# A change to a kernel

A Trainium2 kernel in Tile for eight cores. Each change is traced through the code before it is run; then its result is given, and at the end why.

## The inputs

From the reference program:

~~~python
kernel_name = 'mk_decoder_preln_d1_seqx_r8_6ad89b'
~~~

The reference program's inputs, by name, type and shape, before any split over the cores:

~~~text
x: bfloat16 [16, 128, 256]
ctx_2048: bfloat16 [16, 128, 256]
L0_attn_q_a_w: bfloat16 [256, 192]
L0_attn_q_a_ln_w: bfloat16 [192]
L0_attn_q_b_w: bfloat16 [192, 6144]
L0_attn_kv_a_w: bfloat16 [256, 128]
L0_attn_kv_a_ln_w: bfloat16 [64]
L0_attn_kv_b_w: bfloat16 [64, 8192]
L0_attn_o_w: bfloat16 [4096, 256]
L0_xattn_time_decay: bfloat16 [256]
L0_xattn_time_first: bfloat16 [256]
L0_ffn_Wr: bfloat16 [256, 8]
L0_ffn_Wg: bfloat16 [8, 256, 176]
L0_ffn_Wu: bfloat16 [8, 256, 176]
L0_ffn_Wd: bfloat16 [8, 176, 256]
L0_ffn_Sg: bfloat16 [256, 704]
L0_ffn_Su: bfloat16 [256, 704]
L0_ffn_Sd: bfloat16 [704, 256]
L0_ffn_Wsg: bfloat16 [256, 1]
~~~

## The kernel

This version passes the check below.

~~~python
import numpy as np
import ml_dtypes
from concourse import mybir
import concourse.bass as bass
F32 = mybir.dt.float32
BF16 = mybir.dt.bfloat16
ACT = mybir.ActivationFunctionType
ALU = mybir.AluOpType
AX = mybir.AxisListType
GROUPS = [list(range(8))]
NEG = -1.0e30
A8 = ("core_a", "core_b", "hbm")
def input_shard_spec():
    return {
        "x": (A8, None, None),
        "ctx_2048": (A8, None, None),
        "L0_attn_q_b_w": (None, A8),
        "L0_attn_kv_b_w": (None, A8),
        "L0_attn_o_w": (A8, None),
    }
def _tables():
    t = np.arange(128, dtype=np.float64)
    inv = 1.0 / 10000.0 ** (np.arange(0, 64, 2, dtype=np.float64) / 64)
    ang = t[:, None] * inv[None, :]
    cos, sin = np.cos(ang), np.sin(ang)
    f32 = np.concatenate([np.eye(128), cos, cos, -sin, sin], axis=1).astype(np.float32)
    bf = np.concatenate([np.eye(128), np.tile(cos.T, (4, 1)), np.tile(sin.T, (4, 1))], axis=1)
    sel = np.zeros((9, 17 * 128))
    for f in range(1408):
        sel[f // 176, f] = 0.5
    sel[8, 1408:2112] = 0.5
    return f32, bf.astype(ml_dtypes.bfloat16), sel.astype(ml_dtypes.bfloat16)
def kernel(tc, ins, outs):
    nc = tc.nc
    out = outs[0]
    g = lambda n: ins["L0_" + n][tuple(slice(None) for _ in ins["L0_" + n].shape)]
    tabf_np, tabb_np, sel_np = _tables()
    tabf_d = nc.inline_tensor(tabf_np, name="tabf")
    tabb_d = nc.inline_tensor(tabb_np, name="tabb")
    sel_d = nc.inline_tensor(sel_np, name="seltab")
    with (
        tc.sbuf_pool(name="w", bufs=1) as W,
        tc.sbuf_pool(name="s1", bufs=1) as S1,
        tc.sbuf_pool(name="s2", bufs=2) as S2,
        tc.sbuf_pool(name="s3", bufs=3) as S3,
        tc.sbuf_pool(name="s4", bufs=4) as S4,
        tc.psum_pool(name="psc", bufs=4) as PSC,
        tc.psum_pool(name="ppt", bufs=1) as PPT,
        tc.psum_pool(name="ppo", bufs=1) as PPO,
        tc.psum_pool(name="pmm", bufs=2) as PMM,
    ):
        def mmt(shape, dt=F32):
            return PMM.tile(shape, dt, tag="mm", name="mm")
        def sct(shape, dt=F32):
            return PSC.tile(shape, dt, tag="sc", name="sc")
        allR = W.tile([128, 8, 2, 4, 64], BF16, name="allR")
        allL = W.tile([128, 8, 2, 4, 64], BF16, name="allL")
        allV = W.tile([128, 8, 2, 256], BF16, name="allV")
        qaT = W.tile([128, 2, 2, 128], BF16, name="qaT")
        nc.vector.memset(allR[96:128], 0.0)
        nc.gpsimd.memset(allL[96:128, 0:4], 0.0)
        nc.vector.memset(allL[96:128, 4:8], 0.0)
        nc.vector.memset(qaT[96:128], 0.0)
        mhalf = W.tile([128, 4], F32, name="mhalf")
        nc.gpsimd.memset(mhalf[:], -0.5)
        one4 = W.tile([128, 4], F32, name="one4")
        nc.gpsimd.memset(one4[:], 1.0)
        warm_ = W.tile([128, 4], F32, name="warmpow")
        nc.gpsimd.tensor_tensor(out=warm_[:], in0=one4[:], in1=mhalf[:], op=ALU.pow)
        with tc.block(schedule_with_timeline_sim=True):
            qb = W.tile([96, 2, 768], BF16, name="qb")
            kvb = W.tile([64, 4, 256], BF16, name="kvb")
            ow = W.tile([128, 4, 256], BF16, name="ow")
            tabb = W.tile([128, 384], BF16, name="tabb")
            tabf = W.tile([128, 256], F32, name="tabf")
            xs = W.tile([128, 2, 256], BF16, name="xs")
            wa = W.tile([128, 2, 320], BF16, name="wa")
            nc.sync.dma_start(out=xs[:], in_=ins["x"][:, :, :].rearrange("b t c -> t b c"))
            nc.scalar.dma_start(out=tabb[:], in_=tabb_d[:, :])
            nc.sync.dma_start(out=qb[:], in_=g("attn_q_b_w").rearrange("(k p) n -> p k n", p=96))
            nc.scalar.dma_start(out=kvb[:], in_=g("attn_kv_b_w").rearrange("r (h n) -> r h n", h=4))
            nc.sync.dma_start(out=wa[:, :, 0:192], in_=g("attn_q_a_w").rearrange("(p k) n -> p k n", k=2))
            nc.scalar.dma_start(out=wa[:, :, 192:320], in_=g("attn_kv_a_w").rearrange("(p k) n -> p k n", k=2))
            nc.scalar.dma_start(out=ow[:], in_=g("attn_o_w").rearrange("(h p) n -> p h n", p=128))
            nc.sync.dma_start(out=tabf[:], in_=tabf_d[:, :])
            qln = W.tile([96, 2], BF16, name="qln")
            nc.sync.dma_start(out=qln[:], in_=g("attn_q_a_ln_w").rearrange("(k p) -> p k", p=96), allow_slow_non_contiguous=True)
            kln = W.tile([128, 64], BF16, name="kln")
            nc.sync.dma_start(out=kln[:], in_=g("attn_kv_a_ln_w").unsqueeze(0).to_broadcast([128, 64]))
            cx = W.tile([128, 2, 256], BF16, name="cx")
            nc.sync.dma_start(out=cx[:], in_=ins["ctx_2048"][:, :, :].rearrange("b t c -> t b c"))
            tdb = W.tile([128, 2, 2], BF16, name="tdb")
            nc.sync.dma_start(out=tdb[:, 0, :], in_=g("xattn_time_decay").rearrange("(p k) -> p k", k=2))
            nc.sync.dma_start(out=tdb[:, 1, :], in_=g("xattn_time_first").rearrange("(p k) -> p k", k=2))
            wr = W.tile([128, 2, 9], BF16, name="wr")
            nc.sync.dma_start(out=wr[:, :, 0:8], in_=g("ffn_Wr").rearrange("(p k) n -> p k n", k=2), allow_slow_non_contiguous=True)
            nc.sync.dma_start(out=wr[:, :, 8:9], in_=g("ffn_Wsg").rearrange("(p k) n -> p k n", k=2), allow_slow_non_contiguous=True)
            sel = W.tile([128, 17, 128], BF16, name="sel")
            wg = W.tile([128, 2, 2176], BF16, name="wg")
            wu = W.tile([128, 2, 2176], BF16, name="wu")
            wd = W.tile([128, 17, 256], BF16, name="wd")
            def load_ffn(after):
                ds = []
                for (dst, rt, sh) in ((wg, "ffn_Wg", "ffn_Sg"), (wu, "ffn_Wu", "ffn_Su")):
                    for k in range(2):
                        ds.append(nc.sync.dma_start(
                            out=dst[:, k, 0:1408].rearrange("p (e f) -> p e f", e=8),
                            in_=g(rt).rearrange("e (p k) f -> k p e f", k=2)[k],
                        ))
                    ds.append(nc.sync.dma_start(out=dst[:, :, 1408:2112], in_=g(sh).rearrange("(p k) f -> p k f", k=2)))
                ds.append(nc.sync.dma_start(out=wd[:, 0:11, :], in_=g("ffn_Wd").rearrange("e f n -> (e f) n").rearrange("(j p) n -> p j n", p=128)))
                ds.append(nc.sync.dma_start(out=wd[:, 11:16, :], in_=g("ffn_Sd")[0:640, :].rearrange("(j p) n -> p j n", p=128)))
                ds.append(nc.sync.dma_start(out=wd[0:64, 16, :], in_=g("ffn_Sd")[640:704, :]))
                for d in ds:
                    tc.add_manual_dep(d.ins, after.ins.name, mybir.DependencyInfo(mybir.DependencyClass.Sync, mybir.DependencyReason.DATA), reason="weights after the exchange")
            identb = tabb[:, 0:128]
            cosT = tabb[:, 128:256]
            sinT = tabb[:, 256:384]
            identf = tabf[:, 0:128]
            cosK = tabf[:, 128:192]
            sinK = tabf[:, 192:256]
            def after(inst, dep):
                tc.add_manual_dep(inst.ins, dep.ins.name, mybir.DependencyInfo(mybir.DependencyClass.NoSync, mybir.DependencyReason.DATA), reason="order")
            def rsq(dst, src, eps, n, nm):
                tmp = S1.tile([128, 4], F32, name="rsqtmp" + nm)
                nc.gpsimd.tensor_scalar(out=tmp[:, 0:n], in0=src, scalar1=eps, scalar2=None, op0=ALU.add)
                return nc.gpsimd.tensor_tensor(out=dst, in0=tmp[:, 0:n], in1=mhalf[:, 0:n], op=ALU.pow)
            mvs = {nm: W.tile([128, 2], F32, name="mv_" + nm) for nm in ("x0", "x1", "f0", "f1")}
            rss = {nm: W.tile([128, 1], F32, name="rs_" + nm) for nm in ("x0", "x1", "f0", "f1")}
            def layernorm(src, dst, nm):
                st = S1.tile([128, 6], F32, name="st_" + nm)
                nc.vector.bn_stats(out=st[:], in_=src)
                mv = mvs[nm]
                nc.vector.bn_aggr(out=mv[:], in_=st[:])
                rs = rss[nm]
                rsq(rs[:], mv[:, 1:2], 1e-5, 1, nm)
                if nm[1] == "1":
                    return lambda: nc.vector.tensor_scalar(out=dst, in0=src, scalar1=mv[:, 0:1], scalar2=rs[:], op0=ALU.subtract, op1=ALU.mult)
                nmr = S1.tile([128, 1], F32, name="nmr_" + nm)
                nc.gpsimd.tensor_scalar(out=nmr[:], in0=mv[:, 0:1], scalar1=rs[:], scalar2=-1.0, op0=ALU.mult, op1=ALU.mult)
                return lambda: nc.scalar.activation(dst, src, ACT.Identity, scale=rs[:], bias=nmr[:])
            def warm(src, n):
                pw_ = PPO.tile([128, 256], F32, tag="po", name="po")
                for _ in range(n):
                    nc.tensor.matmul(pw_[:], lhsT=identb, rhs=src, start=True, stop=True)
            CK = W.tile([128, 2, 65], BF16, name="CK")
            nc.gpsimd.memset(CK[:, :, 64:65], 1.0)
            KT = W.tile([128, 2, 3, 128], BF16, name="KT")
            vT = W.tile([128, 2, 2, 128], F32, name="vT")
            qlnf = W.tile([96, 2], F32, name="qlnf")
            kd = W.tile([128, 2, 3, 2, 64], BF16, name="kdA")
            sc = W.tile([128, 2, 2], F32, name="sclA")
            ss = W.tile([128, 2, 2], F32, name="ssA")
            pqs = [None, None]
            def make_k(b):
                pq = pqs[b]
                r1 = S2.tile([128, 64], F32, name="r1")
                r2 = S2.tile([128, 64], F32, name="r2")
                rs = rsA[b][:]
                nc.vector.scalar_tensor_tensor(out=r1[:], in0=pq[:, 64:128], scalar=rs, in1=cosK, op0=ALU.mult, op1=ALU.mult)
                nc.vector.scalar_tensor_tensor(out=r2[:, 0:32], in0=pq[:, 96:128], scalar=rs, in1=sinK[:, 0:32], op0=ALU.mult, op1=ALU.mult)
                nc.vector.scalar_tensor_tensor(out=r2[:, 32:64], in0=pq[:, 64:96], scalar=rs, in1=sinK[:, 32:64], op0=ALU.mult, op1=ALU.mult)
                nc.vector.tensor_tensor(out=kd[:, b, 1, 0, :], in0=r1[:], in1=r2[:], op=ALU.add)
                nc.vector.tensor_copy(kd[:, b, 2, 0, 0:32], kd[:, b, 1, 0, 32:64])
                nc.vector.tensor_scalar(out=kd[:, b, 2, 0, 32:64], in0=kd[:, b, 1, 0, 0:32], scalar1=-1.0, scalar2=None, op0=ALU.mult)
                nc.vector.scalar_tensor_tensor(out=kd[:, b, 0, 0, :], in0=pq[:, 0:64], scalar=sc[:, b, 1:2], in1=kln[:], op0=ALU.mult, op1=ALU.mult)
                nc.vector.tensor_copy(kd[:, b, :, 1, :], kd[:, b, :, 0, :])
                cp = nc.gpsimd.tensor_copy(CK[:, b, 0:64], kd[:, b, 0, 0, :])
                pt = PPT.tile([128, 3, 128], BF16, tag="pt", name="pt")
                for j in range(3):
                    nc.tensor.transpose(pt[:, j, :], kd[:, b, j, :, :].rearrange("p a d -> p (a d)"), identb)
                return nc.vector.tensor_copy(KT[:, b, :, :], pt[:]), cp
            mineR = W.tile([96, 2, 4, 64], BF16, name="mineR")
            mineL = W.tile([96, 2, 4, 64], BF16, name="mineL")
            mineV = W.tile([128, 2, 256], BF16, name="mineV")
            qT = W.tile([128, 4, 2, 96], BF16, name="qT")
            kvT = W.tile([128, 2, 4, 64], BF16, name="kvT")
            qb4 = qb[:].rearrange("p k (h n) -> p k h n", h=4)
            xn = [W.tile([128, 256], BF16, name="xnA%d" % b) for b in range(2)]
            xnT = [W.tile([128, 2, 128], BF16, name="xnT%d" % b) for b in range(2)]
            stA = [W.tile([128, 6], F32, name="stA%d" % b) for b in range(2)]
            mvA = [W.tile([128, 2], F32, name="mvA%d" % b) for b in range(2)]
            rsA = [W.tile([128, 1], F32, name="rsA%d" % b) for b in range(2)]
            qa = [W.tile([128, 192], BF16, name="qaA%d" % b) for b in range(2)]
            def ln_stats(b):
                nc.vector.bn_stats(out=stA[b][:], in_=xs[:, b, :])
                nc.vector.bn_aggr(out=mvA[b][:], in_=stA[b][:])
            epsv = [W.tile([128, 1], F32, name="epsv%d" % b) for b in range(2)]
            kvf = W.tile([128, 128], F32, name="kvf")
            def center(b):
                nc.vector.tensor_scalar(out=xn[b][:], in0=xs[:, b, :], scalar1=mvA[b][:, 0:1], scalar2=None, op0=ALU.subtract)
            def scales(b):
                nc.gpsimd.tensor_scalar(out=epsv[b][:], in0=mvA[b][:, 1:2], scalar1=1e-6, scalar2=1e-11, op0=ALU.mult, op1=ALU.add)
                rsq(rsA[b][:], mvA[b][:, 1:2], 1e-5, 1, "A%d" % b)
            def x_transpose(b):
                pt = sct([128, 2, 128], BF16)
                for k in range(2):
                    nc.tensor.transpose(pt[:, k, :], xn[b][:, k::2], identb)
                nc.vector.tensor_copy(xnT[b][:], pt[:])
            def qkv(b):
                pq_ = sct([128, 320])
                for k in range(2):
                    nc.tensor.matmul(pq_[:], lhsT=xnT[b][:, k, :], rhs=wa[:, k, :], start=(k == 0), stop=(k == 1))
                return pq_
            def squares(b, pq_):
                junk = S2.tile([128, 192], BF16, name="junk")
                nc.scalar.activation(junk[:], pq_[:, 0:192], ACT.Square, scale=192.0 ** -0.5, accum_out=ss[:, b, 0:1])
                junk = S2.tile([128, 192], BF16, name="junk")
                nc.scalar.activation(junk[:, 0:64], pq_[:, 192:256], ACT.Square, scale=0.125, accum_out=ss[:, b, 1:2])
                rsq(sc[:, b, :], ss[:, b, :], epsv[b][:], 2, "B%d" % b)
            def q_scale(b, pq_):
                nc.scalar.activation(qa[b][:], pq_[:, 0:192], ACT.Copy, scale=sc[:, b, 0:1])
            def q_transpose(b):
                ptq = sct([96, 2, 128], BF16)
                for k in range(2):
                    nc.tensor.transpose(ptq[:, k, :], qa[b][:, 96 * k:96 * k + 96], identb)
                nc.scalar.activation(qaT[0:96, 0, b, :], ptq[:, 0, :], ACT.Copy, scale=qlnf[:, 0:1])
                return nc.vector.tensor_scalar(out=qaT[0:96, 1, b, :], in0=ptq[:, 1, :], scalar1=qlnf[:, 1:2], scalar2=None, op0=ALU.mult)
            EARLY = {mybir.EngineType.PE, mybir.EngineType.Activation, mybir.EngineType.DVE, mybir.EngineType.Pool}
            with tc.manual_schedule(engines=EARLY), tc.collective(replica_groups=GROUPS, shared_outs=[allR[0:96], allL[0:96], allV[:]], sems=3) as cc:
                sems = cc.sems
                def share(dst, src, p, sem):
                    return cc.remote_dma_broadcast_einops(
                        dst.rearrange("p r %s -> p r (%s)" % (p, p)), src[:].rearrange("p %s -> p (%s)" % (p, p)),
                        remote_sem=sem, repeat="R p f -> S p R f")
                ln_stats(0)
                nc.vector.tensor_copy(mineR[:], qb4[:, :, :, 128:192])
                center(0)
                psq = sct([128, 4, 2, 96], BF16)
                for h in range(4):
                    for k in range(2):
                        nc.tensor.transpose(psq[:, h, k, :], qb[:, k, h * 192:h * 192 + 128], identb[0:96, 0:96])
                iR = share(allR[0:96], mineR, "k h n", sems[0])
                x_transpose(0)
                scales(0)
                ln_stats(1)
                nc.vector.tensor_copy(qT[:], psq[:])
                psk = sct([128, 2, 4, 64], BF16)
                for h in range(4):
                    for v in range(2):
                        nc.tensor.transpose(psk[:, v, h, :], kvb[:, h, v * 128:v * 128 + 128], identb[0:64, 0:64])
                pq0 = qkv(0)
                nc.vector.tensor_copy(kvT[:], psk[:])
                squares(0, pq0)
                pw = mmt([96, 2, 4, 64])
                for h in range(4):
                    for k in range(2):
                        nc.tensor.matmul(pw[:, k, h, :], lhsT=qT[:, h, k, :], rhs=kvT[:, 0, h, :], start=True, stop=True)
                center(1)
                nc.vector.tensor_copy(mineL[:], pw[:])
                iL = share(allL[0:96], mineL, "k h n", sems[1])
                x_transpose(1)
                nc.vector.tensor_scalar(out=qlnf[:], in0=qln[:], scalar1=192.0 ** -0.5, scalar2=None, op0=ALU.mult)
                q_scale(0, pq0)
                pv = mmt([128, 2, 256])
                for h in range(4):
                    r0 = 64 * (h % 2)
                    nc.tensor.matmul(pv[r0:r0 + 64, h // 2, :], lhsT=kvT[:, 1, h, :], rhs=ow[:, h, :], start=True, stop=True)
                pq1 = qkv(1)
                q_transpose(0)
                nc.vector.tensor_copy(mineV[:], pv[:])
                iV = share(allV[:], mineV, "k n", sems[2])
                scales(1)
                squares(1, pq1)
                q_scale(1, pq1)
                nc.scalar.copy(kvf[:], pq1[:, 192:320])
                pqs[0] = pq0[:, 192:320]
                pqs[1] = kvf[:]
                for (dst, sem, inc) in zip((allR[0:96], allL[0:96], allV[:]), sems, (iR, iL, iV)):
                    cc.wait_inc(sem, inc, acquire=[dst])
            Qlat = W.tile([128, 2, 16, 128], BF16, name="Qlat")
            Qc = W.tile([128, 2, 16, 128], BF16, name="Qc")
            Qs = W.tile([128, 2, 16, 128], BF16, name="Qs")
            RC = W.tile([128, 2, 32], F32, name="RC")
            def proj(dst, src, b, gi):
                for i in range(4):
                    R, hp = 2 * gi + i // 2, i % 2
                    for k in range(2):
                        nc.tensor.matmul(
                            dst[:, i, :], lhsT=src[:, R, k, 2 * hp:2 * hp + 2, :].rearrange("p h n -> p (h n)"), rhs=qaT[:, k, b, :],
                            start=(k == 0), stop=(k == 1))
            def prj(b, gi):
                pX = sct([128, 4, 128])
                proj(pX, allR, b, gi)
                if gi % 2 or b:
                    src = S2.tile([128, 4, 128], BF16, name="X")
                    nc.scalar.copy(src[:], pX[:])
                else:
                    src = pX
                for (dst, tab) in ((Qc, cosT), (Qs, sinT)):
                    nc.vector.tensor_tensor(
                        out=dst[:, b, 4 * gi:4 * gi + 4, :], in0=src[:], in1=tab.unsqueeze(1).to_broadcast([128, 4, 128]), op=ALU.mult)
                pL = mmt([128, 4, 128])
                proj(pL, allL, b, gi)
                nc.scalar.copy(Qlat[:, b, 4 * gi:4 * gi + 4, :], pL[:])
            oT = W.tile([128, 2, 16, 128], BF16, name="oT")
            PTs, ons = {}, {}
            def scores(b, gi):
                sps = [sct([128, 4, 128]) for _ in range(2)]
                for j, Qx in enumerate((Qlat, Qc, Qs)):
                    for par in range(2):
                        r0 = 64 * par
                        nc.tensor.matmul(sps[par][:], lhsT=KT[r0:r0 + 64, b, j, :], rhs=Qx[r0:r0 + 64, b, 4 * gi:4 * gi + 4, :],
                                         start=(j == 0), stop=(j == 2))
                for par in range(2):
                    PT = S4.tile([128, 4, 128], BF16, name="PT")
                    nc.scalar.activation(PT[:], sps[par][:], ACT.Exp)
                    nc.gpsimd.affine_select(out=PT[:], in_=PT[:], pattern=[[0, 4], [1, 128]], base=0, channel_multiplier=-1, compare_op=ALU.is_ge, fill=0.0)
                    PTs[b, gi, par] = PT
            def pv_(b, gi):
                on = S3.tile([128, 4, 2, 64], BF16, name="on")
                ons[b, gi] = on
                for par in range(2):
                    PT = PTs[b, gi, par]
                    po = mmt([128, 4, 65])
                    for i in range(4):
                        nc.tensor.matmul(po[:, i, :], lhsT=PT[:, i, :], rhs=CK[:, b, :], start=True, stop=True)
                    rc = RC[:, b, gi * 8 + par * 4:gi * 8 + par * 4 + 4]
                    nc.vector.reciprocal(rc, po[:, :, 64])
                    nc.vector.tensor_tensor(out=on[:, :, par, :], in0=po[:, :, 0:64], in1=rc.unsqueeze(2).to_broadcast([128, 4, 64]), op=ALU.mult)
            def otr(b, gi):
                on = ons[b, gi]
                pt = PPT.tile([128, 4, 128], BF16, tag="pt", name="pt")
                for i in range(4):
                    nc.tensor.transpose(pt[:, i, :], on[:, i, :, :].rearrange("p a d -> p (a d)"), identb)
                if b == 0:
                    nc.vector.tensor_copy(oT[:, b, 4 * gi:4 * gi + 4, :], pt[:])
                else:
                    nc.scalar.copy(oT[:, b, 4 * gi:4 * gi + 4, :], pt[:])
            prj(0, 0)
            anchor_k, anchor_p = make_k(0)
            prj(0, 1)
            xn2T = W.tile([128, 2, 2, 128], BF16, name="xn2T")
            x2 = W.tile([128, 2, 256], F32, name="x2")
            CT = W.tile([128, 2, 128], BF16, name="CT")
            x1s = [W.tile([128, 256], F32, name="x1_%d" % b) for b in range(2)]
            kns = [W.tile([128, 256], F32, name="kn_%d" % b) for b in range(2)]
            Ds = [W.tile([128, 4, 2, 128], F32, name="D_%d" % b) for b in range(2)]
            nm_b = lambda b, n: n + str(b)
            scan = {n + str(b): W.tile([128, 2, 129], F32, name=n + "_%d" % b) for n in ("PP", "AA", "BB") for b in range(2)}
            def to(p, label="S"):
                while next(p) != label:
                    pass
            def post(b):
                def bnk(shape, dt=F32):
                    if b == 0:
                        return PPO.tile(shape, dt, tag="po", name="po")
                    return PPT.tile(shape, dt, tag="pt", name="pt")
                pp = bnk([128, 256])
                for pr in range(16):
                    nc.tensor.matmul(pp[:], lhsT=oT[:, b, pr, :], rhs=allV[:, pr // 2, pr % 2, :], start=(pr == 0), stop=(pr == 15))
                x1, kn, D = x1s[b], kns[b], Ds[b]
                nc.vector.tensor_tensor(out=x1[:], in0=pp[:], in1=xs[:, b, :], op=ALU.add)
                apply = layernorm(x1[:], kn[:], "x%d" % b)
                if b == 1:
                    yield "S"
                apply()
                if b == 0:
                    yield "S"
                else:
                    yield "q"
                pk = bnk([128, 2, 128])
                for k in range(2):
                    nc.tensor.transpose(pk[:, k, :], kn[:, k::2], identf)
                kT = S1.tile([128, 2, 128], F32, name="kT_%d" % b)
                nc.scalar.copy(kT[:], pk[:])
                PP = scan[nm_b(b, "PP")]
                AA = scan[nm_b(b, "AA")]
                BB = scan[nm_b(b, "BB")]
                for k in range(2):
                    nc.vector.tensor_tensor_scan(out=PP[:, k, 1:129], data0=wdec[:, k:k + 1].to_broadcast([128, 128]), data1=pk[:, k, :], initial=-1e38, op0=ALU.add, op1=ALU.max)
                Q = S1.tile([128, 2, 128], F32, name="Q_%d" % b)
                prev, cur = PP[:, :, 0:128], PP[:, :, 1:129]
                for k in range(2):
                    nc.vector.scalar_tensor_tensor(out=D[:, 0, k, :], in0=PP[:, k, 0:128], scalar=wdec[:, k:k + 1], in1=PP[:, k, 1:129], op0=ALU.add, op1=ALU.subtract)
                nc.gpsimd.tensor_tensor(out=D[:, 1], in0=kT[:], in1=cur, op=ALU.subtract)
                for k in range(2):
                    nc.vector.scalar_tensor_tensor(out=Q[:, k, :], in0=PP[:, k, 0:128], scalar=tdf[:, 1, k:k + 1], in1=kT[:, k, :], op0=ALU.subtract, op1=ALU.subtract)
                nc.vector.tensor_scalar(out=D[:, 2], in0=Q[:], scalar1=0.0, scalar2=None, op0=ALU.min)
                nc.vector.tensor_scalar(out=D[:, 3], in0=Q[:], scalar1=-1.0, scalar2=0.0, op0=ALU.mult, op1=ALU.min)
                yield "S"
                E = S1.tile([128, 4, 2, 128], F32, name="E_%d" % b)
                nc.scalar.activation(E[:, 0:2], D[:, 0:2], ACT.Exp)
                yield "e"
                nc.scalar.activation(E[:, 2:4], D[:, 2:4], ACT.Exp)
                AV = S1.tile([128, 2, 128], F32, name="AV_%d" % b)
                nc.gpsimd.tensor_tensor(out=AV[:], in0=E[:, 1], in1=vT[:, b], op=ALU.mult)
                n1 = D[:, 0]
                n2 = D[:, 1]
                d1 = D[:, 2]
                for k in range(2):
                    nc.vector.tensor_tensor_scan(out=BB[:, k, 1:129], data0=E[:, 0, k, :], data1=E[:, 1, k, :], initial=0.0, op0=ALU.mult, op1=ALU.add)
                yield "a"
                nc.gpsimd.tensor_tensor(out=n2, in0=E[:, 3], in1=vT[:, b], op=ALU.mult)
                nc.vector.tensor_tensor(out=d1, in0=E[:, 2], in1=BB[:, :, 0:128], op=ALU.mult)
                nc.vector.tensor_tensor(out=d1, in0=d1, in1=E[:, 3], op=ALU.add)
                yield "b"
                for k in range(2):
                    nc.vector.tensor_tensor_scan(out=AA[:, k, 1:129], data0=E[:, 0, k, :], data1=AV[:, k, :], initial=0.0, op0=ALU.mult, op1=ALU.add)
                nc.gpsimd.tensor_tensor(out=n1, in0=E[:, 2], in1=AA[:, :, 0:128], op=ALU.mult)
                nc.gpsimd.tensor_tensor(out=n1, in0=n1, in1=n2, op=ALU.add)
                y = D[:, 3]
                yield "m"
                for k in range(2):
                    nc.vector.reciprocal(d1[:, k], d1[:, k])
                yield "c"
                nc.vector.tensor_tensor(out=y, in0=n1, in1=d1, op=ALU.mult)
                yield "S"
                py = bnk([128, 128, 2])
                for k in range(2):
                    nc.tensor.transpose(py[:, :, k], y[:, k, :], identf)
                nc.vector.tensor_tensor(out=x2[:, b, :], in0=py.rearrange("p c k -> p (c k)"), in1=x1[:], op=ALU.add)
                xn2 = S1.tile([128, 256], F32, name="xn2_%d" % b)
                apply = layernorm(x2[:, b, :], xn2, "f%d" % b)
                yield "a"
                apply()
                yield "p"
                pt = bnk([128, 2, 128])
                for k in range(2):
                    nc.tensor.transpose(pt[:, k, :], xn2[:, k::2], identf)
                xf = S1.tile([128, 2, 128], F32, name="xf_%d" % b)
                if b == 0:
                    nc.scalar.copy(xf[:], pt[:])
                    nc.gpsimd.tensor_copy(xn2T[:, :, b, :], xf[:])
                else:
                    nc.vector.tensor_copy(xn2T[:, :, b, :], pt[:])
                    nc.scalar.copy(xf[:], pt[:])
                yield "b"
                pr_ = bnk([128, 9])
                for k in range(2):
                    nc.tensor.matmul(pr_[:], lhsT=xf[:, k, :], rhs=wrf[:, k, :], start=(k == 0), stop=(k == 1))
                lg = pr_
                m8 = S1.tile([128, 8], F32, name="m8_%d" % b)
                nc.vector.max(out=m8[:], in_=lg[:, 0:8])
                C9 = C9s[b]
                nmx = S1.tile([128, 1], F32, name="nmx_%d" % b)
                nc.vector.tensor_scalar(out=nmx[:], in0=m8[:, 0:1], scalar1=-1.0, scalar2=None, op0=ALU.mult)
                yield "c"
                ex = S1.tile([128, 8], F32, name="ex_%d" % b)
                sm = S1.tile([128, 2], F32, name="sm_%d" % b)
                nc.scalar.activation(ex[:], lg[:, 0:8], ACT.Exp, bias=nmx[:], accum_out=sm[:, 0:1])
                nc.scalar.activation(sm[:, 1:2], lg[:, 8:9], ACT.Tanh, scale=0.5)
                nc.gpsimd.tensor_scalar(out=C9[:, 8:9], in0=sm[:, 1:2], scalar1=0.5, scalar2=0.5, op0=ALU.mult, op1=ALU.add)
                yield "d"
                msk = S1.tile([128, 8], F32, name="msk_%d" % b)
                nc.vector.tensor_scalar(out=msk[:], in0=lg[:, 0:8], scalar1=m8[:, 1:2], scalar2=None, op0=ALU.is_ge)
                rcp = S1.tile([128, 1], F32, name="rcp_%d" % b)
                nc.vector.reciprocal(rcp[:], sm[:, 0:1])
                nc.vector.scalar_tensor_tensor(out=C9[:, 0:8], in0=ex[:], scalar=rcp[:], in1=msk[:], op0=ALU.mult, op1=ALU.mult)
                yield "s"
                pt = bnk([128, 128], BF16)
                nc.tensor.transpose(pt[:], C9[:], identb)
                nc.scalar.copy(CT[:, b, :], pt[:])
                yield "S"
            def exact_attention(b):
                mask = Ds[b][:, 0, 0, :]
                nc.gpsimd.memset(mask, 0.0)
                nc.gpsimd.affine_select(out=mask, in_=mask, pattern=[[-1, 128]], base=0, channel_multiplier=1, compare_op=ALU.is_ge, fill=NEG)
                def bank():
                    if b == 0:
                        return PPO.tile([128, 4, 128], BF16, tag="po", name="po")
                    return PPT.tile([128, 4, 128], BF16, tag="pt", name="pt")
                with tc.For_i(0, 16, 4) as g4:
                    on = S3.tile([128, 4, 2, 64], BF16, name="on")
                    Qg = [S3.tile([128, 4, 128], BF16, name=n) for n in ("th", "gs", "cm")]
                    for (q, Qx) in zip(Qg, (Qlat, Qc, Qs)):
                        nc.vector.tensor_copy(q[:], Qx[:, b, bass.ds(g4, 4), :])
                    for par in range(2):
                        r0 = 64 * par
                        sq = sct([128, 4, 128])
                        for i in range(4):
                            for j in range(3):
                                nc.tensor.matmul(sq[:, i, :], lhsT=Qg[j][r0:r0 + 64, i, :],
                                                 rhs=KT[r0:r0 + 64, b, j, :], start=(j == 0), stop=(j == 2))
                        sm = S1.tile([128, 4, 2, 128], F32, name="E_%d" % b).rearrange("p a c t -> p (a c t)")[:, 0:512].rearrange("p (a t) -> p a t", a=4)
                        nc.vector.tensor_tensor(out=sm, in0=sq[:], in1=mask.unsqueeze(1).to_broadcast([128, 4, 128]), op=ALU.add)
                        mx = S1.tile([128, 4], F32, name="mx")
                        nc.vector.reduce_max(out=mx[:], in_=sm, axis=AX.X)
                        nc.vector.tensor_scalar(out=mx[:], in0=mx[:], scalar1=-1.0, scalar2=None, op0=ALU.mult)
                        P = S2.tile([128, 4, 128], BF16, name="X")
                        for i in range(4):
                            nc.scalar.activation(P[:, i, :], sm[:, i, :], ACT.Exp, bias=mx[:, i:i + 1])
                        pt = bank()
                        for i in range(4):
                            nc.tensor.transpose(pt[:, i, :], P[:, i, :], identb)
                        PT = S4.tile([128, 4, 128], BF16, name="PT")
                        nc.vector.tensor_copy(PT[:], pt[:])
                        po = mmt([128, 4, 65])
                        for i in range(4):
                            nc.tensor.matmul(po[:, i, :], lhsT=PT[:, i, :], rhs=CK[:, b, :], start=True, stop=True)
                        rc = S1.tile([128, 4], F32, name="mx")
                        nc.vector.reciprocal(rc[:], po[:, :, 64])
                        nc.vector.tensor_tensor(out=on[:, :, par, :], in0=po[:, :, 0:64], in1=rc[:].unsqueeze(2).to_broadcast([128, 4, 64]), op=ALU.mult)
                    pt = bank()
                    for i in range(4):
                        nc.tensor.transpose(pt[:, i, :], on[:, i, :, :].rearrange("p a d -> p (a d)"), identb)
                    nc.vector.tensor_copy(oT[:, b, bass.ds(g4, 4), :], pt[:])
            badi = W.tile([1, 1], mybir.dt.int32, name="badi")
            def sums_unsafe():
                fc = S1.tile([128, 2, 32], F32, name="fc")
                fl = S1.tile([128, 1], F32, name="fl")
                nc.vector.tensor_scalar(out=fc[:], in0=RC[:], scalar1=1e-20, scalar2=1e20, op0=ALU.max, op1=ALU.min)
                nc.vector.tensor_tensor(out=fc[:], in0=fc[:], in1=RC[:], op=ALU.not_equal)
                nc.vector.tensor_reduce(out=fl[:], in_=fc[:], axis=AX.XY, op=ALU.max)
                pf = mmt([1, 1])
                nc.tensor.matmul(pf[:], lhsT=fl[:], rhs=one4[:, 0:1], start=True, stop=True)
                nc.vector.tensor_copy(badi[:], pf[:])
            def redo_if(done):
                bad = nc.values_load(badi[0:1, 0:1], min_val=0, max_val=128)
                with tc.If(bad > 0):
                    for b in range(2):
                        exact_attention(b)
                        p = post(b)
                        for _ in range(done[b]):
                            to(p)
            hT = W.tile([128, 17, 2, 128], BF16, name="hT")
            fin = W.tile([128, 2, 256], BF16, name="fin")
            allO = [W.tile([128, 8, 256], BF16, name="allO%d" % b) for b in range(2)]
            class FFN:
                def __init__(self, b):
                    self.b, self.t, self.pd = b, {}, None
                def a(self, g):
                    b, m = self.b, min(4, 17 - 4 * g)
                    pg, pu = sct([128, 4, 128]), sct([128, 4, 128])
                    for (dst, w_) in ((pg, wg), (pu, wu)):
                        for i in range(m):
                            j = 4 * g + i
                            for k in range(2):
                                nc.tensor.matmul(dst[:, i, :], lhsT=w_[:, k, 128 * j:128 * j + 128], rhs=xn2T[:, k, b, :], start=(k == 0), stop=(k == 1))
                    th = S3.tile([128, 4, 128], BF16, name="th")
                    nc.scalar.activation(th[:, 0:m], pg[:, 0:m], ACT.Tanh, scale=0.5)
                    gs = S3.tile([128, 4, 128], BF16, name="gs")
                    nc.scalar.copy(gs[:, 0:m], pg[:, 0:m])
                    self.t[g] = dict(m=m, pu=pu, th=th, gs=gs)
                def c(self, g):
                    t = self.t[g]
                    m = t["m"]
                    t["gu"] = gu = S3.tile([128, 4, 128], BF16, name="gu")
                    nc.vector.scalar_tensor_tensor(out=gu[:, 0:m], in0=t["th"][:, 0:m], scalar=1.0, in1=t["pu"][:, 0:m], op0=ALU.add, op1=ALU.mult)
                    if self.b:
                        t["gc"] = gc = S3.tile([128, 4, 128], BF16, name="gc")
                        nc.vector.tensor_tensor(out=gc[:, 0:m], in0=t["gs"][:, 0:m], in1=gu[:, 0:m], op=ALU.mult)
                def q(self, g):
                    t = self.t[g]
                    m = t["m"]
                    pc = mmt([128, 4, 128])
                    for i in range(m):
                        nc.tensor.matmul(pc[:, i, :], lhsT=sel[:, 4 * g + i, :], rhs=CT[:, self.b, :], start=True, stop=True)
                    t["cm"] = cm = S3.tile([128, 4, 128], BF16, name="cm")
                    nc.scalar.copy(cm[:, 0:m], pc[:, 0:m])
                    if not self.b:
                        t["gc"] = gc = S3.tile([128, 4, 128], BF16, name="gc")
                        nc.gpsimd.tensor_tensor(out=gc[:, 0:m], in0=t["gs"][:, 0:m], in1=cm[:, 0:m], op=ALU.mult)
                def h(self, g):
                    t = self.t[g]
                    m = t["m"]
                    nc.vector.tensor_tensor(out=hT[:, 4 * g:4 * g + m, self.b, :], in0=t["gc"][:, 0:m], in1=t["cm" if self.b else "gu"][:, 0:m], op=ALU.mult)
                def d(self, g):
                    if self.pd is None:
                        self.pd = (PPT.tile([128, 256], F32, tag="pt", name="pt") if self.b else PPO.tile([128, 256], F32, tag="po", name="po"))
                    for j in range(4 * g, 4 * g + self.t[g]["m"]):
                        nc.tensor.matmul(self.pd[:], lhsT=hT[:, j, self.b, :], rhs=wd[:, j, :], start=(j == 0), stop=(j == 16))
                    if g == 4:
                        nc.vector.tensor_tensor(out=fin[:, self.b, :], in0=self.pd[:], in1=x2[:, self.b, :], op=ALU.add)
            def send(b):
                with tc.collective(replica_groups=GROUPS, shared_outs=[allO[b][:]], sems=1) as cc:
                    (so,) = cc.sems
                    io = cc.remote_dma_broadcast_einops(allO[b][:], fin[:, b, :], remote_sem=so, repeat="R p f -> S p R f")
                    cc.wait_inc(so, io, acquire=[allO[b][:]])
                nc.sync.dma_start(out=out[:, :, :].rearrange("(r b) t c -> b t r c", r=8)[b], in_=allO[b][:])
            def att(b, s):
                if s < 4:
                    scores(b, s)
                if s < 2:
                    prj(b, s + 2)
                if 0 <= s - 1 < 4:
                    pv_(b, s - 1)
                if 0 <= s - 2:
                    otr(b, s - 2)
            p0, p1 = post(0), post(1)
            att(0, 0)
            att(0, 1)
            q_transpose(1)
            anchor_k, anchor_p = make_k(1)
            load_ffn(anchor_k)
            att(0, 2)
            att(0, 3)
            att(0, 4)
            att(0, 5)
            pt = sct([128, 2, 2, 128], BF16)
            for b in range(2):
                for k in range(2):
                    nc.tensor.transpose(pt[:, b, k, :], cx[:, b, k::2], identb)
            nc.scalar.copy(vT[:], pt[:])
            after(nc.gpsimd.memset(sel[:], 0.0), anchor_p)
            nc.scalar.dma_start(out=sel[0:9], in_=sel_d[:, :].rearrange("e (j f) -> e j f", j=17))
            after(nc.gpsimd.memset(wg[:, :, 2112:2176], 0.0), anchor_p)
            after(nc.gpsimd.memset(wu[:, :, 2112:2176], 0.0), anchor_p)
            after(nc.gpsimd.memset(wd[64:128, 16, :], 0.0), anchor_p)
            tdf = W.tile([128, 2, 2], F32, name="tdf")
            after(nc.vector.tensor_copy(tdf[:], tdb[:]), anchor_k)
            wrf = W.tile([128, 2, 9], F32, name="wrf")
            after(nc.vector.tensor_copy(wrf[:], wr[:]), anchor_k)
            wdec = W.tile([128, 2], F32, name="wdec")
            nc.scalar.activation(wdec[:], tdf[:, 0, :], ACT.Exp)
            nc.vector.tensor_scalar(out=wdec[:], in0=wdec[:], scalar1=-1.0, scalar2=None, op0=ALU.mult)
            C9s = [W.tile([128, 128], BF16, name="C9_%d" % b) for b in range(2)]
            for b in range(2):
                after(nc.gpsimd.memset(C9s[b][:], 0.0), anchor_p)
                for (n, v) in (("PP", -1e38), ("AA", 0.0), ("BB", 0.0)):
                    after(nc.gpsimd.memset(scan[nm_b(b, n)][:, :, 0:1], v), anchor_p)
            to(p0)
            prj(1, 0)
            prj(1, 1)
            att(1, 0)
            att(1, 1)
            att(1, 2)
            att(1, 3)
            att(1, 4)
            att(1, 5)
            to(p0)
            sums_unsafe()
            to(p1)
            to(p0)
            redo_if((3, 1))
            def warm(n):
                pw_ = mmt([128, 512])
                for _ in range(n):
                    nc.tensor.matmul(pw_[:], lhsT=identb, rhs=wg[:, 0, 0:512], start=True, stop=True)
            f0, f1 = FFN(0), FFN(1)
            with tc.manual_schedule(engines=EARLY):
                to(p1, "q")
                to(p0, "a")
                to(p1, "S")
                warm(6)
                to(p0, "p")
                to(p1, "e")
                to(p0, "b")
                to(p1, "a")
                to(p0, "c")
                to(p0, "d")
                f0.a(0)
                to(p1, "b")
                to(p0, "s")
                to(p0, "S")
                f0.a(1)
                to(p1, "m")
                f0.c(0)
                to(p1, "c")
                f0.q(0)
                f0.a(2)
                to(p1, "S")
                f0.c(1)
                to(p1, "a")
                f0.q(1)
                f0.a(3)
                f0.h(0)
                to(p1, "p")
                f0.c(2)
                to(p1, "b")
                f0.d(0)
                f0.c(3)
                to(p1, "c")
                f0.q(2)
                f0.a(4)
                f0.h(1)
                to(p1, "d")
                to(p1, "s")
                f0.q(3)
                f1.a(0)
                f0.d(1)
                to(p1, "S")
                f0.h(2)
                f0.c(4)
                f0.q(4)
                f0.d(2)
                f1.q(0)
                f1.a(1)
                f0.h(3)
                f1.c(0)
                f0.d(3)
                f0.h(4)
                f1.h(0)
                f0.d(4)
                send(0)
                f1.q(1)
                f1.c(1)
                f1.a(2)
                f1.d(0)
                f1.h(1)
                f1.q(2)
                f1.c(2)
                f1.a(3)
                f1.d(1)
                f1.h(2)
                f1.q(3)
                f1.c(3)
                f1.a(4)
                f1.d(2)
                f1.h(3)
                f1.q(4)
                f1.c(4)
                f1.d(3)
                f1.h(4)
                f1.d(4)
                send(1)
~~~

## The check

Each version is built for the chip and then run in the instruction-level simulator with its race detector on. The run must end, and the outputs must be finite and agree with the reference within bounds. A version can fail by a data race, a semaphore race, a deadlock, NaN or inf, wrong values, a read of memory that it has not written, or a refusal by the build. The simulator fills memory that was never written with NaN and refuses most reads of bytes that still belong to an earlier tile. Tile gives a tile its slot at its first write; tiles of one tag take their slots in the order in which the code first writes them, while other ready work may be reordered; a deadlock over slots is found when the kernel is built. The race detector takes semaphore waits and drains, with what follows from them, as order. Queue order serves between TensorE's matmuls and transposes, except in the row-tile case below; on another engine it does not order a compute instruction's write after an earlier compute instruction's read, whatever the distance. It also counts as data races, when nothing orders them, two engines on one PSUM bank and 32-partition quadrant, reads included; two matmuls from different row tiles of one tiling mode into one bank and quadrant; and two Pool instructions in which different Q7 cores both read or both write the same 16 partitions, the cores being counted from each operand's start partition. A wait on an engine's compute instruction covers its earlier compute instructions. Most reads of SBUF or PSUM bytes last written under another tensor's name are refused, padding included.

## Change 1, to the kernel above

~~~diff
--- before.py
+++ after.py
@@ -423,8 +423,8 @@
                     nc.scalar.copy(xf[:], pt[:])
                     nc.gpsimd.tensor_copy(xn2T[:, :, b, :], xf[:])
                 else:
+                    nc.scalar.copy(xf[:], pt[:])
                     nc.vector.tensor_copy(xn2T[:, :, b, :], pt[:])
-                    nc.scalar.copy(xf[:], pt[:])
                 yield "b"
                 pr_ = bnk([128, 9])
                 for k in range(2):
@@ -462,7 +462,7 @@
                     return PPT.tile([128, 4, 128], BF16, tag="pt", name="pt")
                 with tc.For_i(0, 16, 4) as g4:
                     on = S3.tile([128, 4, 2, 64], BF16, name="on")
-                    Qg = [S3.tile([128, 4, 128], BF16, name=n) for n in ("th", "gs", "cm")]
+                    Qg = [S4.tile([128, 4, 128], BF16, name=n) for n in ("th", "gs", "cm")]
                     for (q, Qx) in zip(Qg, (Qlat, Qc, Qs)):
                         nc.vector.tensor_copy(q[:], Qx[:, b, bass.ds(g4, 4), :])
                     for par in range(2):
@@ -527,29 +527,31 @@
                             j = 4 * g + i
                             for k in range(2):
                                 nc.tensor.matmul(dst[:, i, :], lhsT=w_[:, k, 128 * j:128 * j + 128], rhs=xn2T[:, k, b, :], start=(k == 0), stop=(k == 1))
-                    th = S3.tile([128, 4, 128], BF16, name="th")
+                    th = S4.tile([128, 4, 128], BF16, name="th")
                     nc.scalar.activation(th[:, 0:m], pg[:, 0:m], ACT.Tanh, scale=0.5)
-                    gs = S3.tile([128, 4, 128], BF16, name="gs")
+                    gs = S4.tile([128, 4, 128], BF16, name="gs")
                     nc.scalar.copy(gs[:, 0:m], pg[:, 0:m])
                     self.t[g] = dict(m=m, pu=pu, th=th, gs=gs)
                 def c(self, g):
                     t = self.t[g]
                     m = t["m"]
-                    t["gu"] = gu = S3.tile([128, 4, 128], BF16, name="gu")
+                    t["gu"] = gu = S4.tile([128, 4, 128], BF16, name="gu")
                     nc.vector.scalar_tensor_tensor(out=gu[:, 0:m], in0=t["th"][:, 0:m], scalar=1.0, in1=t["pu"][:, 0:m], op0=ALU.add, op1=ALU.mult)
-                    if self.b:
-                        t["gc"] = gc = S3.tile([128, 4, 128], BF16, name="gc")
-                        nc.vector.tensor_tensor(out=gc[:, 0:m], in0=t["gs"][:, 0:m], in1=gu[:, 0:m], op=ALU.mult)
+                def g(self, g):
+                    t = self.t[g]
+                    m = t["m"]
+                    t["gc"] = gc = S4.tile([128, 4, 128], BF16, name="gc")
+                    nc.vector.tensor_tensor(out=gc[:, 0:m], in0=t["gs"][:, 0:m], in1=t["gu"][:, 0:m], op=ALU.mult)
                 def q(self, g):
                     t = self.t[g]
                     m = t["m"]
                     pc = mmt([128, 4, 128])
                     for i in range(m):
                         nc.tensor.matmul(pc[:, i, :], lhsT=sel[:, 4 * g + i, :], rhs=CT[:, self.b, :], start=True, stop=True)
-                    t["cm"] = cm = S3.tile([128, 4, 128], BF16, name="cm")
+                    t["cm"] = cm = S4.tile([128, 4, 128], BF16, name="cm")
                     nc.scalar.copy(cm[:, 0:m], pc[:, 0:m])
                     if not self.b:
-                        t["gc"] = gc = S3.tile([128, 4, 128], BF16, name="gc")
+                        t["gc"] = gc = S4.tile([128, 4, 128], BF16, name="gc")
                         nc.gpsimd.tensor_tensor(out=gc[:, 0:m], in0=t["gs"][:, 0:m], in1=cm[:, 0:m], op=ALU.mult)
                 def h(self, g):
                     t = self.t[g]
@@ -640,6 +642,7 @@
                 to(p0, "c")
                 to(p0, "d")
                 f0.a(0)
+                warm(2)
                 to(p1, "b")
                 to(p0, "s")
                 to(p0, "S")
@@ -654,53 +657,59 @@
                 to(p1, "a")
                 f0.q(1)
                 f0.a(3)
+                warm(5)
                 f0.h(0)
                 to(p1, "p")
                 f0.c(2)
                 to(p1, "b")
                 f0.d(0)
+                f0.a(4)
                 f0.c(3)
                 to(p1, "c")
                 f0.q(2)
-                f0.a(4)
+                f1.a(0)
                 f0.h(1)
                 to(p1, "d")
+                f0.c(4)
                 to(p1, "s")
                 f0.q(3)
-                f1.a(0)
+                f1.c(0)
+                f1.a(1)
                 f0.d(1)
                 to(p1, "S")
                 f0.h(2)
-                f0.c(4)
                 f0.q(4)
                 f0.d(2)
                 f1.q(0)
-                f1.a(1)
+                f1.g(0)
+                f1.c(1)
                 f0.h(3)
-                f1.c(0)
                 f0.d(3)
                 f0.h(4)
+                f0.d(4)
                 f1.h(0)
-                f0.d(4)
                 send(0)
                 f1.q(1)
-                f1.c(1)
                 f1.a(2)
+                f1.g(1)
                 f1.d(0)
+                f1.c(2)
                 f1.h(1)
                 f1.q(2)
-                f1.c(2)
                 f1.a(3)
+                f1.g(2)
                 f1.d(1)
+                f1.c(3)
+                f1.q(3)
                 f1.h(2)
-                f1.q(3)
-                f1.c(3)
                 f1.a(4)
                 f1.d(2)
-                f1.h(3)
                 f1.q(4)
                 f1.c(4)
+                f1.g(3)
+                f1.g(4)
+                f1.h(3)
+                f1.h(4)
                 f1.d(3)
-                f1.h(4)
                 f1.d(4)
                 send(1)
~~~

### Trace

1. The diff, in order.
 - `post`: for b == 1 the ACT copy into `xf` now precedes the DVE copy into `xn2T`. Both read the bank of tag `pt`.
 - `exact_attention`: `Qg` (tags `th`, `gs`, `cm`) comes from `S4` instead of `S3`.
 - `FFN`: `th`, `gs`, `gu`, `cm`, `gc` move from `S3` (3 bufs) to `S4` (4 bufs). The b = 1 `gc` product leaves `c` for a new method `g`.
 - Schedule: `warm(2)` and `warm(5)` are added (tag `mm`). `f0.a(4)`, `f1.a(0)`, `f0.c(4)`, `f1.c(0)`, `f1.a(1)` move earlier (tag `sc`). The `f1` tail is reordered with `g`, and `f0.d(4)` goes before `f1.h(0)`.

2. The swap in `post`. Could ACT and DVE read one PSUM bank together? The Trainium skill's PSUM page says that two different engines reading one bank and quadrant collide, reads included. Both access the same tile `pt`, and Tile serializes same-bank pairs of engines within a tensor, so DVE now waits for ACT rather than ACT for DVE. `xf` is written before `pr_` reads it, and `xn2T[:, :, 1, :]` before `f1.a(0)`, which comes after `to(p1, "c")`. The next `bnk` tile, `pr_`, waits for both readers, each earlier in the code. This closes.

3. Space. Five tags of 4*128*2 = 1024 bytes gain one buffer each, +5120 bytes. Bytes per partition, with tiles padded to 32:
 - `W`: `allR`, `allL`, `allV`, `qaT` 25600; small constants 96; `qb` to `wa` 11264; `qln` to `wr` 1280; `sel`, `wg`, `wu`, `wd` 30464; `mvs`, `rss` 256; `CK` to `ss` 5504; `mineR` to `kvT` 5632; `xn` to `kvf` 3584; `Qlat`, `Qc`, `Qs`, `RC` 24832; `oT` 8192; `xn2T` to `scan` 22208; `badi`, `hT`, `fin`, `allO` 17952; `tdf`, `wrf`, `wdec`, `C9s` 672. Sum 157536.
 - `S1`: `E` 8192, five pairs of 1 KiB (`kT`, `Q`, `AV`, `xn2`, `xf`) 10240, small tags 1152. Sum 19584.
 - `S2`: 2*(256+256+384+1024) = 3840.
 - `S3`: only `on`, 3*1024 = 3072. `S4`: six tags * 4 * 1024 = 24576.
 Total 208608. The Trainium skill's SBUF page gives about 208 KiB usable. The remainder is about 4,200 bytes. It fits by this count, though the margin is thin and any hidden allocation of the builder is not printed.

4. PSUM slots of `sc` (4 banks, two per `a`). PE runs in written order here, and it is enough that every release is written before the `a` that needs it. `pg` is released by its own `a`'s ACT reads; `pu` by `c`.
 - `f0.a(0)` and `f0.a(1)` take two banks each; `f0.c(0)` is written before `f0.a(2)` and `f0.c(1)` before `f0.a(3)`, so two are free for each.
 - `f0.a(4)`: it is enough that `f0.c(2)` is written before `to(p1, "b")`. Present.
 - `f1.a(0)`: `f0.c(3)` is enough, written two calls earlier.
 - `f1.a(1)`: `f0.c(4)` is enough, moved up to just after `to(p1, "d")`.
 - `f1.a(2)` comes after `f1.c(0)`, `f1.a(3)` after `f1.c(1)`, `f1.a(4)` after `f1.c(2)`: each is written before.
 No PE instruction waits on a release behind it.

5. Slots of `mm` (2). `warm(6)`, `warm(2)`, `f0.q(0)`, `f0.q(1)`, `warm(5)`, `f0.q(2)` alternate. `warm(5)` takes the bank of `f0.q(0)`, whose reader is the ACT copy into `cm`, issued earlier. `warm(2)` and `warm(5)` use the later `def warm(n)`, so one argument is right; `wg[:, 0, 0:512]` lies inside the loaded `[0:1408]`. Their output is never read, and each matmul has start and stop. Closed.

6. SBUF slots with four buffers: it is enough that the last reader of tile k comes before tile k+4.
 - `th`: `c` is the reader. `f0.a(4)` needs `f0.c(0)`, `f1.a(1)` needs `f0.c(2)`, `f1.a(4)` needs `f1.c(0)`. All earlier.
 - `gs`: for b = 0 the Pool product in `q`; for b = 1, `g`. `f1.a(0)` needs `f0.q(1)`, `f1.a(1)` needs `f0.q(2)`, `f1.a(2)` comes after `f0.q(3)`, `f1.a(3)` after `f0.q(4)`, `f1.a(4)` needs `f1.g(0)`. All earlier.
 - `gu`: `f0.c(4)` comes after `f0.h(0)`; `f1.c(0)` needs `f0.h(1)`, written before `to(p1, "d")`; `f1.c(1)` comes after `f0.h(2)`; `f1.c(2)` after `f0.h(3)`; `f1.c(3)` after `f0.h(4)`; `f1.c(4)` after `f1.g(0)`. All earlier.
 - `gc`: `f0.q(4)` needs `f0.h(0)`; `f1.g(0)` `f0.h(1)`; `f1.g(1)` `f0.h(2)`; `f1.g(3)` `f0.h(4)`; `f1.g(4)` `f1.h(0)`. All earlier.
 - `cm`: `f1.q(4)` needs `f1.h(0)`, written before `send(0)`. Earlier.
 Since each release precedes its taker in the written order, that order itself is a valid execution and no slot cycle exists.

7. Data of the new method. Is `t["gc"]` set before `h` for b = 1? `f1.g(0)` precedes `f1.h(0)`, `g(1)` `h(1)`, `g(2)` `h(2)`, and `g(3)`, `g(4)` precede `h(3)`, `h(4)`. Each `g(k)` follows `c(k)`, which sets `gu`. `h` multiplies `gc` by `cm`, giving `gs*gu*cm` as formerly. `def g(self, g)` lives in class scope and does not replace the lambda `g`. `f0` still gets `gc` in `q` and never calls `g`. Operands are SBUF bf16 on DVE.

8. Accumulation and send. `f0.d(0)` to `f0.d(4)` run in order, each after its `h`; so do the `f1` ones, with `start` at j = 0 and `stop` at 16, in separate banks `po` and `pt`. `f1.d(0)` takes `pt` after `p1` ended. `f1.q(0)` follows `to(p1, "S")`, which writes `CT[:, 1, :]`. `fin[:, 0, :]` is written in `f0.d(4)` before `send(0)`; `f1.h(0)` in between writes only `hT[:, 0:4, 1, :]`. Semaphores are untouched.

9. `exact_attention` under `tc.If`: three `Qg` tiles per traced body, each written by `tensor_copy` before its matmuls; the larger pool only adds a slot. Closed.

10. Weighing: the riskiest new access is `f1.a(1)` on the `sc` banks, closed by `f0.c(4)` written before it. The one residual doubt is the roughly 4,200 bytes of SBUF left. The forecast is a pass.

Verdict before the run: it passes the check (chance of passing: 85 in 100).

### Result

The version passed the check.

## Why change 1 passed

A near version deadlocked:

~~~text
concourse.bass_interp.DeadlockException: Deadlock detected!
Tile gu_1560 (needed by I-1561, InstTensorScalarPtr from kernel.py::539) is waiting for a slot of tag 'gu' (without tag= or offset=, a tile's tag is its name) of pool 's3' (bufs=3); all of that tag's slots are held by gu_1475, gu_1498, gu_1544.
If the tiles on a line above must be live at the same time, raise bufs= for their tag or give some of them another tag.
Core 0, ins I-1591, InstTensorTensor from kernel.py::559 deadlocked waiting for instruction I-1561, InstTensorScalarPtr from kernel.py::539 to start in instruction I-1591
[cut]
~~~

From that version to this one (the hunks that bear on the fault; 3 others are left out):

~~~diff
--- before.py
+++ after.py
@@ -536,10 +536,10 @@
                     t = self.t[g]
                     m = t["m"]
-                    t["gu"] = gu = S3.tile([128, 4, 128], BF16, name="gu")
+                    t["gu"] = gu = S4.tile([128, 4, 128], BF16, name="gu")
                     nc.vector.scalar_tensor_tensor(out=gu[:, 0:m], in0=t["th"][:, 0:m], scalar=1.0, in1=t["pu"][:, 0:m], op0=ALU.add, op1=ALU.mult)
                 def g(self, g):
                     t = self.t[g]
                     m = t["m"]
-                    t["gc"] = gc = S3.tile([128, 4, 128], BF16, name="gc")
+                    t["gc"] = gc = S4.tile([128, 4, 128], BF16, name="gc")
                     nc.vector.tensor_tensor(out=gc[:, 0:m], in0=t["gs"][:, 0:m], in1=t["gu"][:, 0:m], op=ALU.mult)
                 def q(self, g):
~~~

The place most likely to break is `f1.c(0)`, which this change places after `f0.q(3)` and before `f0.h(2)`. The `gu` tiles are first written in the order f0.c(0) to f0.c(4), then f1.c(0), so `f1.c(0)` takes the sixth. For b = 0 the last reader of a `gu` is `h`. With four slots the sixth tile waits for the second, freed by `f0.h(1)`, which is written before `to(p1, "d")`. `S4.tile([128, 4, 128], BF16, name="gu")` gives that fourth slot.

In the near version the pool is `s3` with bufs=3, so the sixth tile waits for the third, freed by `f0.h(2)`. `manual_schedule` covers DVE, and `f0.h(2)` stands behind `f1.c(0)` there. The message fits: `gu_1560` (likely that of `f1.c(0)`) waits while `gu_1475`, `gu_1498`, `gu_1544` (likely f0.c(2), c(3), c(4)) hold all slots. I-1591, a TensorTensor at the line of `h` (likely `f0.h(2)`), waits for I-1561. No other DVE instruction is written between them.

The deciding rule, from the message and the stated slot rule: where a tile's slot can be freed only by instructions on the same fixed queue as the one that needs it, such an instruction must stand ahead of that one. Recounting at three slots, `th`, `gs`, `gc` and `cm` would be in order.

On a chip. No chip run of this version is shown, and a pass in the simulator leaves that open.

The trace in hindsight. The forecast was right. Step 6 decided it: "`f1.c(0)` needs `f0.h(1)`, written before `to(p1, "d")`" is the release that the fourth slot makes enough.

Step 4 has one false count: `f0.c(3)` is "written two calls earlier" than `f1.a(0)`. The lines between are `to(p1, "c")` and `f0.q(2)`, so it is three calls earlier; the order still holds.

The byte sum of step 3 recounts to 208608, leaving about 4,200 of about 212,800, and the pass settles its doubt about hidden allocations for the build. Step 10 names `f1.a(1)` on the `sc` banks as riskiest; the near run, with one `gu` buffer fewer, failed at the `gu` slot instead. No step rests on left-out lines.

To carry over. When calls in a manually scheduled block are moved so that a producer runs ahead of consumers of earlier tiles of its tag, index the tiles in first-write order and check that the release of tile k minus bufs stands ahead of tile k's writer in the written order; that is enough.
